# Segment softmax: overlapping the per-head exponentials with the write-back of the results, and moving the carry fix-up results to another buffer

A Trainium2 kernel in raw Bass, reviewed for correctness before it was run.

## The reference

~~~python
import numpy as np
import jax
import jax.numpy as jnp
def _softmax(x, axis=-1):
    return jax.nn.softmax(x, axis=axis)
def _gelu(x):
    return jax.nn.gelu(x, approximate=True)
def _silu(x):
    return jax.nn.silu(x)
def _sigmoid(x):
    return jax.nn.sigmoid(x)
def _layernorm(x, axis=-1, eps=1e-05):
    m = jnp.mean(x, axis=axis, keepdims=True)
    v = jnp.var(x, axis=axis, keepdims=True)
    return (x - m) / jnp.sqrt(v + eps)
def _scatter_add(tgt, idx, src, axis=0):
    return tgt.at[idx].add(src)
def _segment_sum(src, seg, n):
    return jax.ops.segment_sum(src, seg, n)
kernel_name = 'mk_gnn_resnorm_d2_gnn_r8_ada28f'
def setup_inputs(seed: int=0):
    np.random.seed(seed)
    _w = jnp.asarray
    def _rec_inputs():
        import jax
        import jax.numpy as jnp
        _gk = jax.random.key(seed)
        x = -0.0005121 + 1.001 * jax.random.normal(jax.random.fold_in(_gk, 1), (6250, 160), jnp.float32)
        _s = jax.random.randint(jax.random.fold_in(_gk, 2), (100000,), 0, 6250, jnp.int32)
        _d = jax.random.randint(jax.random.fold_in(_gk, 3), (100000,), 0, 6250, jnp.int32)
        _loop = jnp.arange(6250, dtype=jnp.int32)
        src = jnp.concatenate([_s, _d, _loop])
        dst = jnp.concatenate([_d, _s, _loop])
        _o = jnp.argsort(dst, stable=True)
        src = src[_o]
        dst = dst[_o]
        edge_attr_16 = jax.random.uniform(jax.random.fold_in(_gk, 12), (206250, 16), jnp.float32, 0.0, 1)
        edge_attr_4 = 0.000898722 + 1.00012 * jax.random.normal(jax.random.fold_in(_gk, 13), (206250, 4), jnp.float32)
        edge_attr_64 = 0.000152336 + 1.00009 * jax.random.normal(jax.random.fold_in(_gk, 14), (206250, 64), jnp.float32)
        return (x, src, dst, edge_attr_16, edge_attr_4, edge_attr_64)
    x, src, dst, edge_attr_16, edge_attr_4, edge_attr_64 = _rec_inputs()
    def _L0_gnn_setup():
        import jax, jax.numpy as jnp
        import numpy as np
        N, E = (2500, 40000)
        CS, CV = (64, 32)
        AS_, AV, H = (16, 8, 4)
        NB = 16
        SQRT3 = 1.7320508075688772
        SQRT2 = 1.4142135623730951
        EPS = 1e-05
        def _cg_tp(s, v, y0, y1, w_ss, w_sv, w_vs, w_vv0, w_vv1):
            out_s = jnp.concatenate([w_ss * s * y0[:, None], w_vv0 * (jnp.einsum('eci,ei->ec', v, y1) / SQRT3)], axis=-1)
            out_v = jnp.concatenate([(w_sv * s)[:, :, None] * y1[:, None, :], (w_vs * jnp.ones_like(v[..., 0]))[..., None] * v * y0[:, None, None], (w_vv1 * jnp.ones_like(v[..., 0]))[..., None] * (jnp.cross(v, y1[:, None, :]) / SQRT2)], axis=1)
            return (out_s, out_v)
        def _equiv_layernorm(s, v, gamma_s, beta_s, gamma_v):
            mu = jnp.mean(s, axis=-1, keepdims=True)
            var = jnp.var(s, axis=-1, keepdims=True)
            s_n = (s - mu) * jax.lax.rsqrt(var + EPS) * gamma_s + beta_s
            rms = jnp.sqrt(jnp.mean(jnp.sum(v * v, axis=-1), axis=-1, keepdims=True) + EPS)
            v_n = v / rms[..., None] * gamma_v[None, :, None]
            return (s_n, v_n)
        key = jax.random.key(seed)
        ks = jax.random.split(key, 26)
        def rn(k, shape, fan):
            return jax.random.normal(k, shape, jnp.float32) / np.sqrt(fan)
        D1S, D1V = (CS + CV, CS + 2 * CV)
        WN = 2 * CS + 3 * CV
        inp = {'node': jax.random.normal(ks[0], (N, CS + 3 * CV), jnp.float32), 'edge_index': jax.random.randint(ks[1], (2, E), 0, N, jnp.int64 if jax.config.jax_enable_x64 else jnp.int32), 'rbf': jax.random.uniform(ks[2], (E, NB), jnp.float32), 'rsh': jax.random.normal(ks[3], (E, 4), jnp.float32), 'gamma_s': jnp.ones((CS,), jnp.float32), 'beta_s': jnp.zeros((CS,), jnp.float32), 'gamma_v': jnp.ones((CV,), jnp.float32), 'Ws_src': rn(ks[4], (CS, CS), CS), 'Wv_src': rn(ks[5], (CV, CV), CV), 'Ws_dst': rn(ks[6], (CS, CS), CS), 'Wv_dst': rn(ks[7], (CV, CV), CV), 'W_rbf': rn(ks[8], (NB, WN), NB), 'W_alpha': rn(ks[9], (D1S, H * AS_), D1S), 'alpha_dot': rn(ks[10], (1, H, AS_), AS_), 'Ws_val': rn(ks[11], (D1S, CS), D1S), 'Wv_val': rn(ks[12], (D1V, CV), D1V), 'Wg': rn(ks[13], (CS, CV), CS), 'w2_ss': rn(ks[14], (CS,), 1), 'w2_sv': rn(ks[15], (CS,), 1), 'w2_vs': rn(ks[16], (CV,), 1), 'w2_vv0': rn(ks[17], (CV,), 1), 'w2_vv1': rn(ks[18], (CV,), 1), 'Ws_vlin': rn(ks[19], (D1S, H * AS_), D1S), 'Wv_vlin': rn(ks[20], (D1V, H * AV), D1V), 'Wps': rn(ks[21], (H * AS_, CS), H * AS_), 'Wpv': rn(ks[22], (H * AV, CV), H * AV)}
        return inp
    _L0_gnn_all = _L0_gnn_setup()
    _L0_gnn_in = {k: v for k, v in _L0_gnn_all.items() if k in ('gamma_s', 'beta_s', 'gamma_v', 'Ws_src', 'Wv_src', 'Ws_dst', 'Wv_dst', 'W_rbf', 'W_alpha', 'alpha_dot', 'Ws_val', 'Wv_val', 'Wg', 'w2_ss', 'w2_sv', 'w2_vs', 'w2_vv0', 'w2_vv1', 'Ws_vlin', 'Wv_vlin', 'Wps', 'Wpv')}
    del _L0_gnn_all
    def _L1_gnn_setup():
        import jax, jax.numpy as jnp
        import numpy as np
        N = 6250
        E = 62500
        MUL0 = 64
        MUL1 = 32
        DIM_KEY = 64
        WEIGHT_NUMEL = 64 + 64 + 32 + 32 + 32
        def _irreps_linear(s, v, w0, w1):
            so = s @ w0 * w0.shape[0] ** (-0.5)
            vo = jnp.einsum('nui,uv->nvi', v, w1) * w1.shape[0] ** (-0.5)
            return (so, vo)
        key = jax.random.key(seed)
        ks = jax.random.split(key, 12)
        x = jax.random.normal(ks[0], (N, MUL0 + 3 * MUL1), dtype=jnp.float32)
        edge_src = jax.random.randint(ks[1], (E,), 0, N, dtype=jnp.int32)
        edge_dst = jax.random.randint(ks[2], (E,), 0, N, dtype=jnp.int32)
        edge_query = jax.random.normal(ks[3], (E, DIM_KEY), dtype=jnp.float32)
        edge_sh = jax.random.normal(ks[4], (E, 4), dtype=jnp.float32)
        si_w0 = jax.random.normal(ks[5], (MUL0, MUL0), dtype=jnp.float32)
        si_w1 = jax.random.normal(ks[6], (MUL1, MUL1), dtype=jnp.float32)
        lin1_w0 = jax.random.normal(ks[7], (MUL0, MUL0), dtype=jnp.float32)
        lin1_w1 = jax.random.normal(ks[8], (MUL1, MUL1), dtype=jnp.float32)
        tp_weight = jax.random.normal(ks[9], (DIM_KEY, WEIGHT_NUMEL), dtype=jnp.float32)
        lin2_w0 = jax.random.normal(ks[10], (MUL0 + MUL1, MUL0), dtype=jnp.float32)
        lin2_w1 = jax.random.normal(ks[11], (MUL0 + MUL1, MUL1), dtype=jnp.float32)
        return {'x': x, 'edge_src': edge_src, 'edge_dst': edge_dst, 'edge_query': edge_query, 'edge_sh': edge_sh, 'si_w0': si_w0, 'si_w1': si_w1, 'lin1_w0': lin1_w0, 'lin1_w1': lin1_w1, 'tp_weight': tp_weight, 'lin2_w0': lin2_w0, 'lin2_w1': lin2_w1}
    _L1_gnn_all = _L1_gnn_setup()
    _L1_gnn_in = {k: v for k, v in _L1_gnn_all.items() if k in ('si_w0', 'si_w1', 'lin1_w0', 'lin1_w1', 'tp_weight', 'lin2_w0', 'lin2_w1')}
    del _L1_gnn_all
    return {'x': x, 'src': src, 'dst': dst, 'edge_attr_16': edge_attr_16, 'edge_attr_4': edge_attr_4, 'edge_attr_64': edge_attr_64, 'L0_gnn_gamma_s': _L0_gnn_in['gamma_s'], 'L0_gnn_beta_s': _L0_gnn_in['beta_s'], 'L0_gnn_gamma_v': _L0_gnn_in['gamma_v'], 'L0_gnn_Ws_src': _L0_gnn_in['Ws_src'], 'L0_gnn_Wv_src': _L0_gnn_in['Wv_src'], 'L0_gnn_Ws_dst': _L0_gnn_in['Ws_dst'], 'L0_gnn_Wv_dst': _L0_gnn_in['Wv_dst'], 'L0_gnn_W_rbf': _L0_gnn_in['W_rbf'], 'L0_gnn_W_alpha': _L0_gnn_in['W_alpha'], 'L0_gnn_alpha_dot': _L0_gnn_in['alpha_dot'], 'L0_gnn_Ws_val': _L0_gnn_in['Ws_val'], 'L0_gnn_Wv_val': _L0_gnn_in['Wv_val'], 'L0_gnn_Wg': _L0_gnn_in['Wg'], 'L0_gnn_w2_ss': _L0_gnn_in['w2_ss'], 'L0_gnn_w2_sv': _L0_gnn_in['w2_sv'], 'L0_gnn_w2_vs': _L0_gnn_in['w2_vs'], 'L0_gnn_w2_vv0': _L0_gnn_in['w2_vv0'], 'L0_gnn_w2_vv1': _L0_gnn_in['w2_vv1'], 'L0_gnn_Ws_vlin': _L0_gnn_in['Ws_vlin'], 'L0_gnn_Wv_vlin': _L0_gnn_in['Wv_vlin'], 'L0_gnn_Wps': _L0_gnn_in['Wps'], 'L0_gnn_Wpv': _L0_gnn_in['Wpv'], 'L1_gnn_si_w0': _L1_gnn_in['si_w0'], 'L1_gnn_si_w1': _L1_gnn_in['si_w1'], 'L1_gnn_lin1_w0': _L1_gnn_in['lin1_w0'], 'L1_gnn_lin1_w1': _L1_gnn_in['lin1_w1'], 'L1_gnn_tp_weight': _L1_gnn_in['tp_weight'], 'L1_gnn_lin2_w0': _L1_gnn_in['lin2_w0'], 'L1_gnn_lin2_w1': _L1_gnn_in['lin2_w1']}
def reference(x, src, dst, edge_attr_16, edge_attr_4, edge_attr_64, L0_gnn_gamma_s, L0_gnn_beta_s, L0_gnn_gamma_v, L0_gnn_Ws_src, L0_gnn_Wv_src, L0_gnn_Ws_dst, L0_gnn_Wv_dst, L0_gnn_W_rbf, L0_gnn_W_alpha, L0_gnn_alpha_dot, L0_gnn_Ws_val, L0_gnn_Wv_val, L0_gnn_Wg, L0_gnn_w2_ss, L0_gnn_w2_sv, L0_gnn_w2_vs, L0_gnn_w2_vv0, L0_gnn_w2_vv1, L0_gnn_Ws_vlin, L0_gnn_Wv_vlin, L0_gnn_Wps, L0_gnn_Wpv, L1_gnn_si_w0, L1_gnn_si_w1, L1_gnn_lin1_w0, L1_gnn_lin1_w1, L1_gnn_tp_weight, L1_gnn_lin2_w0, L1_gnn_lin2_w1):
    import jax
    import jax.numpy as jnp
    def _L0_gnn_ref(node, rbf, rsh, gamma_s, beta_s, gamma_v, Ws_src, Wv_src, Ws_dst, Wv_dst, W_rbf, W_alpha, alpha_dot, Ws_val, Wv_val, Wg, w2_ss, w2_sv, w2_vs, w2_vv0, w2_vv1, Ws_vlin, Wv_vlin, Wps, Wpv, edge_index):
        import jax, jax.numpy as jnp
        import numpy as np
        N, E = (2500, 40000)
        CS, CV = (64, 32)
        AS_, AV, H = (16, 8, 4)
        NB = 16
        SQRT3 = 1.7320508075688772
        SQRT2 = 1.4142135623730951
        EPS = 1e-05
        def _cg_tp(s, v, y0, y1, w_ss, w_sv, w_vs, w_vv0, w_vv1):
            out_s = jnp.concatenate([w_ss * s * y0[:, None], w_vv0 * (jnp.einsum('eci,ei->ec', v, y1) / SQRT3)], axis=-1)
            out_v = jnp.concatenate([(w_sv * s)[:, :, None] * y1[:, None, :], (w_vs * jnp.ones_like(v[..., 0]))[..., None] * v * y0[:, None, None], (w_vv1 * jnp.ones_like(v[..., 0]))[..., None] * (jnp.cross(v, y1[:, None, :]) / SQRT2)], axis=1)
            return (out_s, out_v)
        def _equiv_layernorm(s, v, gamma_s, beta_s, gamma_v):
            mu = jnp.mean(s, axis=-1, keepdims=True)
            var = jnp.var(s, axis=-1, keepdims=True)
            s_n = (s - mu) * jax.lax.rsqrt(var + EPS) * gamma_s + beta_s
            rms = jnp.sqrt(jnp.mean(jnp.sum(v * v, axis=-1), axis=-1, keepdims=True) + EPS)
            v_n = v / rms[..., None] * gamma_v[None, :, None]
            return (s_n, v_n)
        n = node.shape[0]
        e = rsh.shape[0]
        s = node[:, :CS]
        v = node[:, CS:].reshape(n, CV, 3)
        s_n, v_n = _equiv_layernorm(s, v, gamma_s, beta_s, gamma_v)
        src, dst = (edge_index[0], edge_index[1])
        msg_s = (s_n @ Ws_src)[src] + (s_n @ Ws_dst)[dst]
        msg_v = jnp.einsum('ncx,cd->ndx', v_n, Wv_src)[src] + jnp.einsum('ncx,cd->ndx', v_n, Wv_dst)[dst]
        y0, y1 = (rsh[:, 0], rsh[:, 1:4])
        w1 = rbf @ W_rbf
        m1_s, m1_v = _cg_tp(msg_s, msg_v, y0, y1, w1[:, :CS], w1[:, CS:2 * CS], w1[:, 2 * CS:2 * CS + CV], w1[:, 2 * CS + CV:2 * CS + 2 * CV], w1[:, 2 * CS + 2 * CV:])
        a = (m1_s @ W_alpha).reshape(e, H, AS_)
        a = jnp.where(a > 0, a, 0.2 * a)
        a = jnp.sum(a * alpha_dot, axis=-1, keepdims=True)
        amax = jax.ops.segment_max(a, dst, num_segments=n)
        amax = jnp.where(jnp.isfinite(amax), amax, 0.0)
        ex = jnp.exp(a - amax[dst])
        den = jax.ops.segment_sum(ex, dst, num_segments=n)
        alpha = ex / (den[dst] + 1e-16)
        val_s = m1_s @ Ws_val
        val_v = jnp.einsum('ecx,cd->edx', m1_v, Wv_val)
        val_v = val_v * jax.nn.sigmoid(val_s @ Wg)[..., None]
        val_s = jax.nn.sigmoid(val_s)
        m2_s, m2_v = _cg_tp(val_s, val_v, y0, y1, w2_ss, w2_sv, w2_vs, w2_vv0, w2_vv1)
        hs = (m2_s @ Ws_vlin).reshape(e, H, AS_)
        hv = jnp.einsum('ecx,cd->edx', m2_v, Wv_vlin).reshape(e, H, AV, 3)
        h = jnp.concatenate([hs, hv.reshape(e, H, AV * 3)], axis=-1)
        agg = jax.ops.segment_sum(alpha * h, dst, num_segments=n)
        agg_s = agg[:, :, :AS_].reshape(n, H * AS_)
        agg_v = agg[:, :, AS_:].reshape(n, H * AV, 3)
        out = node + jnp.concatenate([agg_s @ Wps, jnp.einsum('ncx,cd->ndx', agg_v, Wpv).reshape(n, CV * 3)], axis=-1)
        return out
    def _L1_gnn_ref(x, edge_src, edge_dst, edge_query, edge_sh, si_w0, si_w1, lin1_w0, lin1_w1, tp_weight, lin2_w0, lin2_w1):
        import jax, jax.numpy as jnp
        import numpy as np
        N = 6250
        E = 62500
        MUL0 = 64
        MUL1 = 32
        DIM_KEY = 64
        WEIGHT_NUMEL = 64 + 64 + 32 + 32 + 32
        def _irreps_linear(s, v, w0, w1):
            so = s @ w0 * w0.shape[0] ** (-0.5)
            vo = jnp.einsum('nui,uv->nvi', v, w1) * w1.shape[0] ** (-0.5)
            return (so, vo)
        n = x.shape[0]
        s_in = x[:, :MUL0]
        v_in = x[:, MUL0:].reshape(n, MUL1, 3)
        si_s, si_v = _irreps_linear(s_in, v_in, si_w0, si_w1)
        s_skip = jnp.concatenate([si_s, si_v.reshape(n, 3 * MUL1)], axis=1)
        h_s, h_v = _irreps_linear(s_in, v_in, lin1_w0, lin1_w1)
        es = h_s[edge_src]
        ev = h_v[edge_src]
        w = edge_query @ tp_weight
        w0, w1, w2a, w2b, w3 = (w[:, :64], w[:, 64:128], w[:, 128:160], w[:, 160:192], w[:, 192:224])
        sh_s = edge_sh[:, 0:1]
        sh_v = edge_sh[:, 1:4]
        out0 = w0 * es * sh_s
        out1 = (w1 * es)[:, :, None] * sh_v[:, None, :]
        out2 = 2.0 ** (-0.5) * (w2a * sh_s)[:, :, None] * ev + 0.5 * w2b[:, :, None] * jnp.cross(ev, sh_v[:, None, :])
        out3 = 3.0 ** (-0.5) * w3 * jnp.sum(ev * sh_v[:, None, :], axis=-1)
        edge_x = jnp.concatenate([out0, out1.reshape(-1, 3 * MUL0), out2.reshape(-1, 3 * MUL1), out3], axis=1)
        agg = jax.ops.segment_sum(edge_x, edge_dst, num_segments=n)
        a0 = agg[:, :64]
        a1 = agg[:, 64:256].reshape(n, 64, 3)
        a2 = agg[:, 256:352].reshape(n, 32, 3)
        a3 = agg[:, 352:384]
        scal = jnp.concatenate([a0, a3], axis=1) @ lin2_w0 * (MUL0 + MUL1) ** (-0.5)
        vec = jnp.einsum('nui,uv->nvi', jnp.concatenate([a1, a2], axis=1), lin2_w1) * (MUL0 + MUL1) ** (-0.5)
        conv_out = jnp.concatenate([scal, vec.reshape(n, 3 * MUL1)], axis=1)
        return s_skip + conv_out / 10.0
    edge_index = jnp.stack([src, dst])
    x = _layernorm(x + _L0_gnn_ref(x, edge_attr_16, edge_attr_4, L0_gnn_gamma_s, L0_gnn_beta_s, L0_gnn_gamma_v, L0_gnn_Ws_src, L0_gnn_Wv_src, L0_gnn_Ws_dst, L0_gnn_Wv_dst, L0_gnn_W_rbf, L0_gnn_W_alpha, L0_gnn_alpha_dot, L0_gnn_Ws_val, L0_gnn_Wv_val, L0_gnn_Wg, L0_gnn_w2_ss, L0_gnn_w2_sv, L0_gnn_w2_vs, L0_gnn_w2_vv0, L0_gnn_w2_vv1, L0_gnn_Ws_vlin, L0_gnn_Wv_vlin, L0_gnn_Wps, L0_gnn_Wpv, edge_index), axis=-1)
    x = _layernorm(x + _L1_gnn_ref(x, src, dst, edge_attr_64, edge_attr_4, L1_gnn_si_w0, L1_gnn_si_w1, L1_gnn_lin1_w0, L1_gnn_lin1_w1, L1_gnn_tp_weight, L1_gnn_lin2_w0, L1_gnn_lin2_w1), axis=-1)
    return x
_drawn_inputs = setup_inputs
def setup_inputs(seed=0):
    import zlib
    import numpy as np
    out = dict(_drawn_inputs(seed))
    spreads = {'L0_gnn_gamma_s': (1.0, 0.6), 'L0_gnn_beta_s': (0.0, 0.8), 'L0_gnn_gamma_v': (1.0, 0.6)}
    factors = {'L0_gnn_Wv_src': 2.714, 'L0_gnn_w2_vv1': 4.418}
    for name, (base, spread) in spreads.items():
        noise = np.random.default_rng([zlib.crc32(name.encode()), seed]).standard_normal(out[name].shape)
        drawn = base * np.exp(spread * noise) if base else spread * noise
        out[name] = jnp.asarray(drawn.astype(out[name].dtype))
    for name, factor in factors.items():
        out[name] = (out[name] * factor).astype(out[name].dtype)
    return out
~~~

## The kernel before

This version passed the check below.

Parts that the change does not touch are left out, as marked.

~~~python
from contextlib import ExitStack
import concourse.bass as bass
from concourse import mybir
import numpy as np
ALU = mybir.AluOpType
ACT = mybir.ActivationFunctionType
AX = mybir.AxisListType.X
F32 = mybir.dt.float32
I32 = mybir.dt.int32
P = 128
NODES = 6250
EDGES = 206250
CS, CV, H, AS, AV, NB = 64, 32, 4, 16, 8, 16
V3 = 3 * CV
C = CS + V3
BLOCKS = -(-NODES // P)
SUPER = -(-EDGES // 512) + (-(-EDGES // 512)) % 2
STEPS = SUPER + BLOCKS - 1
SCANG = -(-SUPER * 4 // P)
SCANT = SCANG * P
WY = 224
BIG = 1.5e38
FAR = 1 << 20
EPS = 1e-5
STEPS += STEPS % 2
LOADS = -(-STEPS // 8) * 8
PACK = [
# ... lines 28 to 36 left out
PLACE, PACKW = {}, 0
# ... lines 38 to 40 left out
FIRSTW = PLACE["iota"][1]
class At:
# ... lines 43 to 47 left out
    def __add__(self, d):
        return At(self.n + d, self.turn + (self.place + d) // self.size, (self.place + d) % self.size, self.size)
    def inside(self, count):
        return not isinstance(self.n, int) or 0 <= self.n < count
def loop(eng, body, first, last, count, size=8):
    lo = 8
    hi = (count - 8) // size * size
    for m in range(first, lo):
        body(At(m, m // size, m % size, size))
    with eng.Fori(lo // size, hi // size) as i:
# ... lines 58 to 64 left out
def gnn(nc, io):
    tab_src = nc.dram_tensor("tab_src", [BLOCKS * P, C], F32).ap()
    tab_dst = nc.dram_tensor("tab_dst", [BLOCKS * P, C], F32).ap()
    tab_conv = nc.dram_tensor("tab_conv", [BLOCKS * P, C], F32).ap()
    h_dram = nc.dram_tensor("h_dram", [SUPER, P, 4 * C], F32).ap()
    with ExitStack() as top:
        pack = top.enter_context(nc.sbuf_tensor("pack_sb", [P, PACKW], F32))
        nodes = top.enter_context(nc.sbuf_tensor("nodes", [P, BLOCKS, C], F32))
        block128 = top.enter_context(nc.sbuf_tensor("block128", [P, STEPS], F32))
        step_s = top.enter_context(nc.sbuf_tensor("step_s", [P, LOADS], I32))
        step_b = top.enter_context(nc.sbuf_tensor("step_b", [P, STEPS], I32))
        yy = top.enter_context(nc.sbuf_tensor("yy", [P, 4 * SUPER], F32))
        psum = top.enter_context(nc.psum_tensor("psum", [P, 8, 512], F32))
# ... lines 78 to 80 left out
        def w(name):
            rows, at, cols = PLACE[name]
            return pack[0:rows, at:at + cols]
        g["w"] = w
        attention_input(nc, g)
        with ExitStack() as mid:
            g["agg"] = mid.enter_context(nc.sbuf_tensor("agg0", [P, BLOCKS, C + H], F32))
            with ExitStack() as upper:
                g["alpha"] = upper.enter_context(nc.sbuf_tensor("alpha", [P, SCANT, H], F32))
                attention_edges(nc, g)
                g["dst_of"] = upper.enter_context(nc.sbuf_tensor("dst_of", [P, 4 * SUPER], I32))
                g["dst_in"] = upper.enter_context(nc.semaphore("dst_in"))
                segment_softmax(nc, g)
                attention_aggregate(nc, g)
            g["agg1"] = mid.enter_context(nc.sbuf_tensor("agg1", [P, BLOCKS, 384], F32))
# ... lines 96 to 99 left out
SEVENS = [(a, a + 7) for a in range(0, BLOCKS, 7)]
LATE0 = SEVENS[:-1] + [(42, 46), (46, 49)]
ARRIVALS = [(0, 3), (3, 7), (7, 21), (21, 49)]
def attention_input(nc, g):
# ... lines 104 to 108 left out
    with ExitStack() as ctx:
        def sb(name, shape, dt=F32):
            return ctx.enter_context(nc.sbuf_tensor(f"ai_{name}", shape, dt))
        def sem(name):
            return ctx.enter_context(nc.semaphore(f"ai_{name}"))
# ... lines 114 to 127 left out
        x_in = [sem(f"x_in{u}") for u in range(len(ARRIVALS))]
        chain, summed, multiplied, squared = sem("chain"), sem("summed"), sem("multiplied"), sem("squared")
        phase, rooted, turned, kept, mapped, evicted = (sem(x) for x in (
            "phase", "rooted", "turned", "kept", "mapped", "evicted"))
        stored = [sem("stored0"), sem("stored1")]
        b_t, b_o = banks[0:2], banks[2:6]
        chunk_of = [c for c, (a, z) in enumerate(EARLY0) for _ in range(a, z)]
        rows = [t.rearrange("(b p) c -> p b c", p=P) for t in tables]
        with nc.Block() as block:
            @block.sync
            def _(sp):
# ... lines 139 to 141 left out
                sp.dma_start(yraw[:, :, :], io["yall"]).then_inc(y_in, 16)
                for c, (a, z) in enumerate(EARLY0):
                    cut = (a + z + 1) // 2
                    for lo, hi in ((a, cut), (cut, z)):
# ... lines 146 to 152 left out
            def _(act):
# ... lines 154 to 160 left out
                act.wait_ge(early, 32)
                for c, (a, z) in enumerate(EARLY0):
                    for b in range(a, z):
                        act.wait_ge(turned, b + 1)
# ... lines 165 to 180 left out
            def _(dve):
                links = [0]
                def link(ins):
                    links[0] += 1
                    ins.then_inc(chain, 1)
                    dve.wait_ge(chain, links[0])
                def norm(c, p):
                    a, z = EARLY0[c]
# ... lines 189 to 194 left out
                    if p == 0:
                        for u, (lo, hi) in enumerate(ARRIVALS):
                            if lo <= a < hi:
                                dve.wait_ge(x_in[u], 16)
# ... lines 199 to 204 left out
                    elif p == 2:
                        wait(dve, rooted, c)
                        dve.tensor_tensor(sn, s, mean1[:, 0:n].unsqueeze(2).to_broadcast([P, n, CS]), ALU.subtract)
                        ins = dve.tensor_scalar(var1[:, 1, 0:n], var[:, 1, 0:n], 1.0 / CV, EPS, ALU.mult, ALU.add)
                    elif p == 3:
# ... lines 210 to 225 left out
                for c in range(4):
                    ins = dve.tensor_scalar(begun[:, c, :], w("count"), start2[:, c:c + 1], None, ALU.is_ge)
                ins.then_inc(chain, 1)
                links[0] += 1
                for p in range(8):
                    norm(0, p)
                dve.wait_ge(summed, 1)
                link(dve.tensor_copy(s_f[:, :], banks[6][:, 0:STEPS]))
                link(dve.tensor_tensor(b_f[:, :], w("count"), s_f[:, :], ALU.subtract))
                dve.tensor_scalar(g["block128"][:, :], b_f[:, :], float(P), None, ALU.mult)
                dve.tensor_copy(g["step_s"][:, 0:STEPS], s_f[:, :])
                dve.memset(g["step_s"][:, STEPS:LOADS], 0)
                dve.tensor_scalar(g["step_b"][:, :], b_f[:, :], float(BLOCKS - 1), None, ALU.min)
                for c, (a, z) in enumerate(EARLY0):
                    n = z - a
                    for b in range(a, z):
# ... lines 242 to 244 left out
                        elif b == a:
# ... lines 246 to 251 left out
                            dots_of = w("adot").rearrange("p (h a) -> p h a", a=18)[:, :, 0:AS]
                            dve.tensor_scalar(dots_of, dots_of, 0.8, None, ALU.mult).then_inc(chain, 1)
                            links[0] += 1
                        elif b == a + 1:
# ... lines 256 to 260 left out
                        elif b == a + 2:
                            dve.wait_ge(multiplied, 1)
                            dve.wait_ge(chain, links[0])
                            dve.tensor_scalar(w("m1_0")[:, 136:168], banks[7][:, 0:32], w("k1_0"), None, ALU.mult)
                            heads = w("m1_0")[:, 0:72].rearrange("p (h a) -> p h a", a=18)
                            dve.tensor_tensor(dotw[:, :].rearrange("p (h a) -> p h a", a=AS), heads[:, :, 0:AS], dots_of, ALU.mult)\
                                .then_inc(chain, 1)
                            links[0] += 1
                        elif b == a + 3:
                            dve.wait_ge(chain, links[0])
                            dve.tensor_reduce(dots[:, :], dotw[:, :].rearrange("p (h a) -> p h a", a=AS), AX, ALU.add)\
                                .then_inc(chain, 1)
                            links[0] += 1
                        elif b == a + 4:
                            dve.wait_ge(chain, links[0])
                            for at, const in ((AS, 0.25), (AS + 1, -0.25)):
                                dve.tensor_scalar(heads[:, :, at], dots[:, :], const, None, ALU.mult)
# ... lines 278 to 282 left out
            def _(pe):
                pe.wait_ge(chain, 4)
                for c in range(4):
                    ins = pe.matmul(banks[6][:, 0:STEPS], w("ones"), begun[:, c, :], start=(c == 0), stop=(c == 3))
# ... lines 287 to 305 left out
def attention_edges(nc, g):
    w, psum, banks, io = g["w"], g["psum"], g["banks"], g["io"]
    with ExitStack() as ctx:
        def sb(name, shape, dt=F32):
            return ctx.enter_context(nc.sbuf_tensor(f"ae_{name}", shape, dt))
        def sem(name):
            return ctx.enter_context(nc.semaphore(f"ae_{name}"))
# ... lines 313 to 322 left out
        cross, dot = sb("cross", [P, 4, 3, CV]), sb("dot", [P, 4, CV])
        first = [sb(f"first{u}", [P, 4, 352]) for u in range(2)]
        mapped = [sb(f"mapped{u}", [P, 4, 200]) for u in range(2)]
        spare = g["agg"][:, :, :].rearrange("p b c -> p (b c)")
        gated = [spare[:, 1664 * u:1664 * u + 1664].rearrange("p (k b c) -> p k b c", k=4, c=CV) for u in range(4)]
        second = [sb(f"second{u}", [P, 4, 256]) for u in range(2)]
        scored, bent = sb("scored", [P, 4, 72]), sb("bent", [P, 4, CV])
        logit = [sb(f"logit{u}", [P, 16]) for u in range(2)]
        path2 = sb("path2", [P, 4, V3])
        values = [sb(f"values{u}", [P, 4, P]) for u in range(2)]
# ... lines 333 to 355 left out
        def comps(x):
            return x.rearrange("p k (x c) -> p k x c", c=CV)
        def last(x, count):
            return min(x, count * SUPER) if isinstance(x, int) else x
        with nc.Block() as block:
            @block.sync
# ... lines 362 to 405 left out
            def _(dve):
# ... lines 407 to 410 left out
                def cyclic(y5, d):
                    return y5[:, :, d:d + 3].unsqueeze(3).to_broadcast(three)
                def body(m):
                    t = m
                    if t.inside(SUPER):
# ... lines 416 to 420 left out
                        wait(dve, rest_done, t.n - 2)
                        for d, out in enumerate((diag[:, :, :, :], plus[:, :, :, :], minus)):
                            ins = dve.tensor_tensor(out, v, cyclic(ya, d), ALU.mult)
                        ins.then_inc(outer_done, 1)
# ... lines 425 to 433 left out
                    if t.inside(SUPER):
                        dve.wait_ge(outer_done, t.n + 1)
                        wait(dve, first_done, t.n)
                        dve.tensor_tensor(cross[:, :, 2::-2, :], plus[:, :, 0:2, :], minus[:, :, 1:3, :], ALU.subtract)
                        dve.tensor_tensor(cross[:, :, 1, :], plus[:, :, 2, :], minus[:, :, 0, :], ALU.subtract).then_inc(cross_done, 1)
                    t = m + 1
                    if t.inside(SUPER):
# ... lines 441 to 448 left out
                    if t.inside(SUPER):
                        out = first[t.slot]
                        wait(dve, bent_done, t.n - 2)
                        dve.tensor_reduce(dot[:, :, :], diag[:, :, :, :].rearrange("p k x c -> p k c x"), AX, ALU.add)\
# ... lines 453 to 466 left out
                    if t.inside(SUPER):
# ... lines 468 to 472 left out
                        dve.wait_ge(dot_done, last(t.n + 3, 1))
                        for d, out in enumerate((diag[:, :, 0:3, :], plus[:, :, :, :], minus)):
                            dve.tensor_tensor(out, here[:, :, 0:6:2, :], cyclic(yb, d), ALU.mult)
                        dve.wait_ge(yy_kept, t.n + 1)
# ... lines 477 to 496 left out
                    if t.inside(SUPER):
# ... lines 498 to 501 left out
                        dve.tensor_tensor(gated[t.slot4][:, :, 9:12:2, :], plus[:, :, 0:2, :], minus[:, :, 1:3, :],
                                          ALU.subtract)
                        dve.tensor_tensor(rest[:, :, 0:CV], plus[:, :, 2, :], minus[:, :, 0, :], ALU.subtract)
                        dve.tensor_reduce(dot[:, :, :], diag[:, :, :, :].rearrange("p k x c -> p k c x"), AX, ALU.add).then_inc(rest_done, 1)
                    t = m + -4
# ... lines 507 to 526 left out
                    if t.inside(SUPER):
                        dve.wait_ge(scored_done, t.n + 1)
                        wait(dve, logit_kept, t.n - 1)
                        dve.tensor_reduce(logit[t.slot][:, :], scored[:, :, :].rearrange("p k (h a) -> p (k h) a", a=18), AX, ALU.add)\
                            .then_inc(logit_done, 1)
                loop(dve, body, -1, SUPER + 4, SUPER, 4)
            @block.tensor
            def _(pe):
                def turn(t, b):
                    lo, rows = P * b, V3 if b == 2 else P
                    for k in range(4):
                        ins = pe.transpose(b_t[b % 2][0:rows, P * k:P * k + P], first[t.slot][:, k, lo:lo + rows], w("ident"))
                    ins.then_inc(pe_turned, 1)
                def turn2(t, b):
# ... lines 541 to 613 left out
            def _(act):
                def keep_maps(t, half):
# ... lines 616 to 618 left out
                    act.activation(gated[t.slot4][:, ks, 8:13:2, :], comps(b_m[:, :, 72:168]), ACT.Sigmoid)
                    act.activation(mapped[t.slot][:, ks, 72:200], b_m[:, :, 168:296], ACT.Copy).then_inc(mapped_kept, 1)
                def keep1(t, b):
                    rows = V3 if b == 2 else P
                    act.wait_ge(pe_turned, 3 * t.n + b + 1)
                    act.activation(first_t[b][0:rows, :], b_t[b % 2][0:rows, :], ACT.Copy).then_inc(kept, 1)
                def keep2(t, b):
                    act.wait_ge(pe_turned2, 3 * t.n + b + 1)
                    act.activation(second_t[b][:, :], b_t[(b + 1) % 2][:, :], ACT.Copy).then_inc(kept2, 1)
                def keep_values(t, half):
                    ks = slice(2 * half, 2 * half + 2)
                    act.wait_ge(pe_values, 2 * t.n + half + 1)
                    act.activation(values[t.slot][:, ks, :], b_h[:, :, 0:P], ACT.Copy)
                    act.activation(hout[t.slot4][:, ks, 0:CS], b_h[:, :, P:192], ACT.Copy).then_inc(values_kept, 1)
                def body(m):
                    t = m + -1
# ... lines 635 to 656 left out
                    if t.inside(SUPER):
                        wait(act, pe_values, 2 * t.n)
                        keep2(t, 0)
                        act.wait_ge(logit_done, t.n + 1)
                        act.activation(g["alpha"][:, bass.ds(4 * t.n, 4), :].rearrange("p k h -> p (k h)"), logit[t.slot][:, :], ACT.Copy)\
                            .then_inc(logit_kept, 1)
                    t = m + -1
                    if t.inside(SUPER):
                        wait(act, outer2_done, t.n - 1)
                        act.activation(yy[t.slot][:, :], g["yy"][:, bass.ds(4 * t.n, 4)], ACT.Copy).then_inc(yy_kept, 1)
                    t = m + -3
                    if t.inside(SUPER):
# ... lines 669 to 684 left out
                loop(act, body, 0, SUPER + 4, SUPER, 4)
def segment_softmax(nc, g):
    w, banks, io, alpha = g["w"], g["banks"], g["io"], g["alpha"]
    with ExitStack() as ctx:
        def sb(name, shape, dt=F32):
            return ctx.enter_context(nc.sbuf_tensor(f"sm_{name}", shape, dt))
        def sem(name):
            return ctx.enter_context(nc.semaphore(f"sm_{name}"))
        logit = sb("logit", [P, H, SCANT])
        forward = sb("forward", [P, H, SCANT])
        backward = alpha[:, :, :].rearrange("p t h -> p (t h)").rearrange("p (h t) -> p h t", h=H)
        dst = [sb(f"dst{i}", [P, SCANT], I32) for i in range(3)]
        gate = sb("gate", [P, 2, SCANT])
        whole4 = sb("whole4", [P, 2, H])
        reach = g["agg"][:, :, :].rearrange("p b c -> p (b c)")[:, 0:2 * SCANT].rearrange("p (d t) -> p d t", d=2)
        ends = sb("ends", [P, 2, H])
        rows = sb("rows", [H, 2, 2, P])
        carry = sb("carry", [H, 2, P + 2])
        first = sb("first", [P, 2, H])
        loaded, turned, kept, chain, ended, swapped, carried, returned, shifted, exped, back, back_kept = (
            sem(x) for x in ("loaded", "turned", "kept", "chain", "ended", "swapped", "carried", "returned",
                             "shifted", "exped", "back", "back_kept"))
        groups = [(h, j, min(4, SCANG - 4 * j)) for h in range(H) for j in range(-(-SCANG // 4))]
        by_group = alpha[:, :, :].rearrange("p (q g) h -> p h g q", g=SCANG)
        with nc.Block() as block:
            @block.sync
            def _(sp):
                for i in range(3):
                    sp.dma_start(dst[i][:, :], io["dst3"][i]).then_inc(loaded, 16)
                sp.dma_start(g["dst_of"][:, :], io["dst_of"]).then_inc(g["dst_in"], 16)
            @block.tensor
            def _(pe):
                for n, (h, j, cnt) in enumerate(groups):
                    wait(pe, kept, n - 3)
                    for i in range(cnt):
                        ins = pe.transpose(banks[n % 4][:, P * i:P * i + P], by_group[:, h, 4 * j + i, :], w("ident"))
                    ins.then_inc(turned, 1)
                for d in range(2):
                    pe.wait_ge(ended, d + 1)
                    pe.transpose(banks[4][0:H, 0:P], ends[:, d, :], w("ident"))
                    pe.transpose(banks[4][0:H, P:2 * P], whole4[:, d, :], w("ident")).then_inc(swapped, 1)
                    pe.wait_ge(carried, d + 1)
                    pe.transpose(banks[5][:, 0:H], carry[0:H, d, 2 * d:2 * d + P], w("ident")[0:H, 0:H]).then_inc(returned, 1)
                for n, (h, j, cnt) in enumerate(groups):
                    pe.wait_ge(exped, h + 1)
                    wait(pe, back_kept, n - 3)
                    for i in range(cnt):
                        at = P * (4 * j + i)
                        ins = pe.transpose(banks[n % 4][:, P * i:P * i + P], logit[:, h, at:at + P], w("ident"))
                    ins.then_inc(back, 1)
            @block.scalar
            def _(act):
                for n, (h, j, cnt) in enumerate(groups):
                    act.wait_ge(turned, n + 1)
                    act.activation(logit[:, h, 512 * j:512 * j + P * cnt], banks[n % 4][:, 0:P * cnt], ACT.Copy).then_inc(kept, 1)
                for h in range(H):
                    act.wait_ge(shifted, h + 1)
                    act.activation(logit[:, h, :], logit[:, h, :], ACT.Exp).then_inc(exped, 1)
                for n, (h, j, cnt) in enumerate(groups):
                    act.wait_ge(back, n + 1)
                    act.activation(by_group[:, h, 4 * j:4 * j + cnt, :],
                                   banks[n % 4][:, 0:P * cnt].rearrange("p (g q) -> p g q", q=P), ACT.Copy).then_inc(back_kept, 1)
            @block.vector
            def _(dve):
                links = [0]
                def link(ins):
                    links[0] += 1
                    ins.then_inc(chain, 1)
                    dve.wait_ge(chain, links[0])
                dve.memset(carry[:, :, :], -BIG)
                dve.wait_ge(loaded, 48)
                for d in range(2):
                    ins = dve.tensor_tensor(gate[:, d, :], dst[0][:, :], dst[1 + d][:, :], ALU.is_equal)
                link(ins)
                link(dve.tensor_scalar(gate[:, :, :], gate[:, :, :], 2 * BIG, -BIG, ALU.mult, ALU.add))
                def flip(x, d):
                    return x[:, ::-1] if d else x
                for d in range(2):
                    ins = dve.tensor_tensor_scan(flip(reach[:, d, :], d), flip(gate[:, d, :], d), flip(gate[:, d, :], d),
                                                 BIG, ALU.min, ALU.min)
                link(ins)
                for d, at in ((0, SCANT - 1), (1, 0)):
                    ins = dve.tensor_copy(whole4[:, d, :], reach[:, d, at:at + 1].to_broadcast([P, H]))
                link(ins)
                def scan(d, out, data, h):
                    return dve.tensor_tensor_scan(flip(out[:, h, :], d), flip(gate[:, d, :], d), flip(data[:, h, :], d),
                                                  -BIG, ALU.min, ALU.max)
                def carry_over(d):
                    dve.wait_ge(swapped, d + 1)
                    link(dve.tensor_copy(rows[:, d, :, :], banks[4][0:H, 0:2 * P].rearrange("p (a q) -> p a q", a=2)))
                    dve.tensor_tensor_scan(flip(carry[:, d, 1:P + 1], d), flip(rows[:, d, 1, :], d), flip(rows[:, d, 0, :], d),
                                           -BIG, ALU.min, ALU.max).then_inc(carried, 1)
                def take(d):
                    dve.wait_ge(returned, d + 1)
                    link(dve.tensor_copy(first[:, d, :], banks[5][:, 0:H]))
                def reached(d, h):
                    return dve.scalar_tensor_tensor(backward[:, h, :], reach[:, d, :], first[:, d, h:h + 1], backward[:, h, :],
                                                    ALU.min, ALU.max)
                dve.wait_ge(kept, len(groups))
                for h in range(H):
                    ins = scan(0, forward, logit, h)
                link(ins)
                dve.tensor_copy(ends[:, 0, :], forward[:, :, SCANT - 1]).then_inc(ended, 1)
                for h in range(H):
                    ins = scan(1, backward, forward, h)
                    if h == 0:
                        carry_over(0)
                    elif h == 1:
                        take(0)
                link(ins)
                dve.tensor_copy(ends[:, 1, :], backward[:, :, 0]).then_inc(ended, 1)
                dve.wait_ge(ended, 2)
                for h in range(H):
                    ins = reached(0, h)
                    if h == 0:
                        carry_over(1)
                    elif h == 1:
                        take(1)
                link(ins)
                for h in range(H + 1):
                    if h < H:
                        reached(1, h).then_inc(chain, 1)
                        links[0] += 1
                    if h:
                        dve.wait_ge(chain, links[0] - (1 if h < H else 0))
                        dve.tensor_tensor(logit[:, h - 1, :], logit[:, h - 1, :], backward[:, h - 1, :], ALU.subtract)\
                            .then_inc(shifted, 1)
def step_loads(sp, at, table, free, loads):
    s = sp.value_load(table[0:1, bass.ds(at.n, 1)], min_val=0, max_val=SUPER - 1)
    for sem, value in free:
        wait(sp, sem, value)
    for out, src, sem in loads:
        sp.dma_start(out, src[bass.ds(s, 1)].rearrange("a p c -> (a p) c")).then_inc(sem, 16)
def eight(nc, kind, table, at, most):
    _, values = nc.values_load_multi_w_load_instructions(table[0:1, bass.ds(at.n, 8)], engines=[kind], min_val=0, max_val=most)
    return values
def attention_aggregate(nc, g):
    w, banks, io, agg, dst_of = g["w"], g["banks"], g["io"], g["agg"], g["dst_of"]
    W = C + H
    ENG = mybir.EngineType
    with ExitStack() as ctx:
        def sb(name, shape, dt=F32):
            return ctx.enter_context(nc.sbuf_tensor(f"ag_{name}", shape, dt))
        def sem(name):
            return ctx.enter_context(nc.semaphore(f"ag_{name}"))
        val = [sb(f"val{u}", [P, 4, C]) for u in range(8)]
        exval = [sb(f"exval{u}", [P, 4, W]) for u in range(4)]
        wide = [sb(f"wide{u}", [P, 4, 3 * H]) for u in range(4)]
        hot = [sb(f"hot{u}", [P, 4, P]) for u in range(4)]
        ends = [sb(f"ends{u}", [P, 4]) for u in range(4)]
        loaded = [sem(f"loaded{u}") for u in range(8)]
        zeroed, hot_done, scalars_done, vectors_done, ex_done, summed, added = (sem(x) for x in (
            "zeroed", "hot_done", "scalars_done", "vectors_done", "ex_done", "summed", "added"))
        iota = banks[4][:, 0:P]
        shares = [banks[5 + u][:, 0:4 * H].rearrange("p (k h) -> p k h", k=4) for u in range(2)]
        with nc.Block() as block:
            @block.sync
            def _(sp):
                s = []
                def body(t):
                    if t.slot8 == 0:
                        s[:] = eight(nc, ENG.SP, g["step_s"], t, SUPER - 1)
                    wait(sp, scalars_done, t.n - 7)
                    wait(sp, vectors_done, t.n - 7)
                    sp.dma_start(val[t.slot8][:, :, :].rearrange("p k c -> p (k c)"),
                                 g["h_dram"][bass.ds(s[t.slot8], 1)].rearrange("a p c -> (a p) c")).then_inc(loaded[t.slot8], 16)
                loop(sp, body, 0, STEPS, STEPS)
            @block.gpsimd
            def _(pool):
                def body(t):
                    pool.wait_ge(loaded[t.slot8], 16 * (t.eighth + 1))
                    wait(pool, summed, t.n - 3)
                    pool.wait_ge(ex_done, t.n + 1)
                    pool.tensor_tensor(exval[t.slot4][:, :, CS:C].rearrange("p k (x c) -> p k x c", c=AV),
                                       val[t.slot8][:, :, CS:C].rearrange("p k (x c) -> p k x c", c=AV),
                                       wide[t.slot4][:, :, :].unsqueeze(3).to_broadcast([P, 4, 3 * H, AV]), ALU.mult)\
                        .then_inc(vectors_done, 1)
                loop(pool, body, 0, STEPS, STEPS)
            @block.scalar
            def _(act):
                act.wait_ge(g["dst_in"], 16)
                def body(t):
# ... lines 867 to 870 left out
                    wait(act, summed, t.n - 3)
                    act.activation(ends[t.slot4][:, :], dst_of[:, bass.ds(4 * s, 4)], ACT.Copy)
                    act.activation(shares[t.slot], ex, ACT.Copy)
                    act.activation(wide[t.slot4][:, :, :].rearrange("p k (x h) -> p k x h", h=H),
                                   ex.unsqueeze(2).to_broadcast([P, 4, 3, H]), ACT.Copy)
                    act.activation(exval[t.slot4][:, :, C:W], ex, ACT.Copy).then_inc(ex_done, 1)
                loop(act, body, 0, STEPS, STEPS)
            @block.vector
# ... lines 879 to 916 left out
def attention_output(nc, g):
    w, banks, agg, nodes = g["w"], g["banks"], g["agg"], g["nodes"]
    LAG = 14
    with ExitStack() as ctx:
        def sb(name, shape):
            return ctx.enter_context(nc.sbuf_tensor(f"ao_{name}", shape, F32))
        def sem(name):
            return ctx.enter_context(nc.semaphore(f"ao_{name}"))
# ... lines 925 to 937 left out
        with nc.Block() as block:
            @block.sync
            def _(sp):
                for c, (a, z) in enumerate(SEVENS):
                    for lo, hi in ((a, a + 4), (a + 4, z)):
                        sp.wait_ge(tabled, hi)
# ... lines 944 to 951 left out
            def _(dve):
# ... lines 953 to 965 left out
                def norm(c, p):
# ... lines 967 to 975 left out
                    elif p == 2:
                        ins = dve.tensor_tensor(x, x, mean1[:, :].unsqueeze(2).to_broadcast(spread), ALU.subtract)
                    elif p == 3:
                        ins = dve.tensor_tensor(square[:, :, :], x, x, ALU.mult)
# ... lines 980 to 1050 left out
            def _(act):
                for m in range(BLOCKS + LAG + 1):
                    b = m
                    if b < BLOCKS:
                        act.wait_ge(u_turned, b + 1)
                        wait(act, u_mapped, b - 1)
                        act.activation(feat_u[b % 2][:, :, :].rearrange("p i q -> p (i q)"), bt_u[b % 2][0:V3, 0:2 * P], ACT.Copy)\
                            .then_inc(u_kept, 1)
                    b = m - LAG
                    if 0 <= b < BLOCKS:
                        act.wait_ge(t_turned, b + 1)
                        wait(act, t_mapped, b - 1)
                        act.activation(feat_t[b % 2][:, :, :].rearrange("p i q -> p (i q)"), bt_t[b % 2][0:V3, 0:2 * P], ACT.Copy)\
                            .then_inc(t_kept, 1)
                    b = m - LAG - 1
                    if 0 <= b < BLOCKS:
                        c = b // 7
                        act.wait_ge(t_mapped, b + 1)
                        if b % 7 == 0:
                            wait(act, stored[c % 2], 32 * (c // 2))
                        act.activation(out[c % 2][:, b % 7, :], bo_t[b % 2][:, 0:C], ACT.Copy).then_inc(tabled, 1)
                    c = (m - 10) // 7
                    if m % 7 == 3 and 0 <= c < len(SEVENS):
                        act.wait_ge(phase, 8 * c + 6)
                        act.activation(dev[:, :], var1[:, :], ACT.Sqrt).then_inc(rooted, 1)
def conv_edges(nc, g):
    w, psum, banks, io, agg = g["w"], g["psum"], g["banks"], g["io"], g["agg1"]
    WW = 224
    with ExitStack() as ctx:
        def sb(name, shape, dt=F32):
            return ctx.enter_context(nc.sbuf_tensor(f"ce_{name}", shape, dt))
        def sem(name):
            return ctx.enter_context(nc.semaphore(f"ce_{name}"))
# ... lines 1084 to 1107 left out
        def comps(x):
            return x.rearrange("p k (x c) -> p k x c", c=CV)
        with nc.Block() as block:
            @block.sync
# ... lines 1112 to 1130 left out
            def _(dve):
# ... lines 1132 to 1134 left out
                def body(m):
# ... lines 1136 to 1162 left out
                    if t.inside(STEPS):
                        dve.wait_ge(outer_done, t.n + 1)
                        wait(dve, prod_done, t.n)
                        dve.tensor_tensor(cross[:, :, 2::-2, :], plus[:, :, 0:2, :], minus[:, :, 1:3, :], ALU.subtract)
                        dve.tensor_tensor(cross[:, :, 1, :], plus[:, :, 2, :], minus[:, :, 0, :], ALU.subtract).then_inc(cross_done, 1)
                        dve.tensor_reduce(dot[:, :, :], diag[:, :, :, :].rearrange("p k x c -> p k c x"), AX, ALU.add).then_inc(dot_done, 1)
                    t = m + 1
# ... lines 1170 to 1227 left out
def conv_output(nc, g):
    w, banks, agg, nodes, io = g["w"], g["banks"], g["agg1"], g["nodes"], g["io"]
    with ExitStack() as ctx:
        def sb(name, shape):
            return ctx.enter_context(nc.sbuf_tensor(f"co_{name}", shape, F32))
        def sem(name):
            return ctx.enter_context(nc.semaphore(f"co_{name}"))
# ... lines 1235 to 1241 left out
        with nc.Block() as block:
            @block.sync
            def _(sp):
                for c, (a, z) in enumerate(LATE0):
                    sp.wait_ge(phase[c % 2], 8 * (c // 2) + 8)
                    sp.dma_start(io["out"][:, a:z, :], nodes[:, a:z, :]).then_inc(stored, 16)
                sp.wait_ge(stored, 16 * len(LATE0))
            @block.vector
            def _(dve):
                def norm(c, p):
# ... lines 1252 to 1262 left out
                    elif p == 2:
                        ins = dve.tensor_tensor(x, x, mean1[u][:, 0:n].unsqueeze(2).to_broadcast(spread), ALU.subtract)
                    elif p == 3:
                        ins = dve.tensor_tensor(square[u][:, 0:n, :], x, x, ALU.mult)
# ... lines 1267 to 1276 left out
                for m in range(1, BLOCKS + 7):
                    b = m - 1
                    if b < BLOCKS:
                        dve.wait_ge(mapped, b + 1)
                        dve.tensor_tensor(nodes[:, b, :], nodes[:, b, :], b_o[b % 4][:, 0:C], ALU.add).then_inc(added, 1)
                    for c, (_, z) in enumerate(LATE0):
                        if m == z:
                            norm(c, 0)
# ... lines 1285 to 1313 left out
            def _(act):
                for m in range(BLOCKS + 6):
                    if m < BLOCKS:
                        act.wait_ge(turned, m + 1)
                        wait(act, mapped, m - 3)
                        act.activation(feat[m % 4][:, :, :].rearrange("p i q -> p (i q)"), b_t[m % 4][:, 0:3 * P], ACT.Copy)\
                            .then_inc(kept, 1)
                    for c, (_, z) in enumerate(LATE0):
                        if m == z + 4:
                            act.wait_ge(phase[c % 2], 8 * (c // 2) + 6)
                            act.activation(dev[c % 2][:, 0:z - LATE0[c][0]], var1[c % 2][:, 0:z - LATE0[c][0]], ACT.Sqrt).then_inc(rooted, 1)
def component_major(a):
    return np.concatenate([a[..., :CS], a[..., CS:].reshape(*a.shape[:-1], CV, 3).swapaxes(-1, -2).reshape(*a.shape[:-1], V3)], -1)
def lay_pack(i):
    W = {name: np.zeros((rows, cols), np.float32) for name, rows, cols in PACK}
# ... lines 1329 to 1358 left out
    W["r2_0"][:, 0] = np.concatenate([L0["w2_vv1"], np.tile(L0["w2_vs"], 3)])
# ... lines 1360 to 1381 left out
    for name, (rows, at, cols) in PLACE.items():
        out[0:rows, at:at + cols] = W[name].reshape(rows, cols)
    return out
def lay_inputs(i):
    E = SUPER * 512
# ... lines 1387 to 1405 left out
    query = query.transpose(0, 1, 3, 2).reshape(SUPER, P, 256)
    return dict(
        pack=lay_pack(i), x=x, eidx=eidx, ey6=ey6, ey8=ey8, sdst=sdst, dst3=dst3,
        rin=np.concatenate([left, right], 2), yall=y.reshape(4 * SUPER, P, 4).transpose(1, 0, 2),
        query=query, dst_of=dst.reshape(4 * SUPER, P).T)
def kernel(**inputs):
# ... lines 1412 to 1417 left out
    for name, a in lay_inputs(inputs).items():
        a = _np.ascontiguousarray(a)
        arrays[f"in_{name}"] = a
        io[name] = nc.dram_tensor(f"in_{name}", a.shape, _mybir.dt.from_np(a.dtype), kind="ExternalInput").ap()
    io["out"] = nc.dram_tensor("out_nodes", (P, BLOCKS, C), F32, kind="ExternalOutput").ap()
# ... lines 1423 to 1425 left out
    got = got.transpose(1, 0, 2).reshape(BLOCKS * P, C)[:NODES]
    return _np.concatenate([got[:, :CS], got[:, CS:].reshape(NODES, 3, CV).swapaxes(1, 2).reshape(NODES, V3)], 1)
~~~

## The change

The Scalar engine used to finish the exponentials of all four heads before it copied any transposed result back into `alpha`. The change interleaves the two: after the exponential of head h it copies back head h-1, so that Tensor transposes and Scalar copies overlap Vector's remaining work. The segment maximum after the carry fix-up now lands in `forward` rather than in `backward`. This leaves `alpha`, whose storage `backward` shares, free for the early write-back.

~~~diff
--- before.py
+++ after.py
@@ -736,15 +736,21 @@
             def _(act):
                 for n, (h, j, cnt) in enumerate(groups):
                     act.wait_ge(turned, n + 1)
                     act.activation(logit[:, h, 512 * j:512 * j + P * cnt], banks[n % 4][:, 0:P * cnt], ACT.Copy).then_inc(kept, 1)
+                def give_back(h):
+                    for n, (of, j, cnt) in enumerate(groups):
+                        if of == h:
+                            act.wait_ge(back, n + 1)
+                            act.activation(by_group[:, h, 4 * j:4 * j + cnt, :],
+                                           banks[n % 4][:, 0:P * cnt].rearrange("p (g q) -> p g q", q=P), ACT.Copy)\
+                                .then_inc(back_kept, 1)
                 for h in range(H):
                     act.wait_ge(shifted, h + 1)
                     act.activation(logit[:, h, :], logit[:, h, :], ACT.Exp).then_inc(exped, 1)
-                for n, (h, j, cnt) in enumerate(groups):
-                    act.wait_ge(back, n + 1)
-                    act.activation(by_group[:, h, 4 * j:4 * j + cnt, :],
-                                   banks[n % 4][:, 0:P * cnt].rearrange("p (g q) -> p g q", q=P), ACT.Copy).then_inc(back_kept, 1)
+                    if h:
+                        give_back(h - 1)
+                give_back(H - 1)
             @block.vector
             def _(dve):
                 links = [0]
                 def link(ins):
@@ -776,10 +782,10 @@
                                            -BIG, ALU.min, ALU.max).then_inc(carried, 1)
                 def take(d):
                     dve.wait_ge(returned, d + 1)
                     link(dve.tensor_copy(first[:, d, :], banks[5][:, 0:H]))
-                def reached(d, h):
-                    return dve.scalar_tensor_tensor(backward[:, h, :], reach[:, d, :], first[:, d, h:h + 1], backward[:, h, :],
+                def reached(d, data, h):
+                    return dve.scalar_tensor_tensor(forward[:, h, :], reach[:, d, :], first[:, d, h:h + 1], data[:, h, :],
                                                     ALU.min, ALU.max)
                 dve.wait_ge(kept, len(groups))
                 for h in range(H):
                     ins = scan(0, forward, logit, h)
@@ -794,21 +800,21 @@
                 link(ins)
                 dve.tensor_copy(ends[:, 1, :], backward[:, :, 0]).then_inc(ended, 1)
                 dve.wait_ge(ended, 2)
                 for h in range(H):
-                    ins = reached(0, h)
+                    ins = reached(0, backward, h)
                     if h == 0:
                         carry_over(1)
                     elif h == 1:
                         take(1)
                 link(ins)
                 for h in range(H + 1):
                     if h < H:
-                        reached(1, h).then_inc(chain, 1)
+                        reached(1, forward, h).then_inc(chain, 1)
                         links[0] += 1
                     if h:
                         dve.wait_ge(chain, links[0] - (1 if h < H else 0))
-                        dve.tensor_tensor(logit[:, h - 1, :], logit[:, h - 1, :], backward[:, h - 1, :], ALU.subtract)\
+                        dve.tensor_tensor(logit[:, h - 1, :], logit[:, h - 1, :], forward[:, h - 1, :], ALU.subtract)\
                             .then_inc(shifted, 1)
 def step_loads(sp, at, table, free, loads):
     s = sp.value_load(table[0:1, bass.ds(at.n, 1)], min_val=0, max_val=SUPER - 1)
     for sem, value in free:
~~~

## The check

The check is the build for the chip, then a run in the instruction-level simulator with its race detector on. The run must end, and the outputs must be finite and agree with the reference within bounds. The ways it can end:

A. it passes
B. a data race: two accesses to the same memory (SBUF, PSUM or DRAM) that nothing orders, a PSUM bank conflict among them
C. a semaphore race: a wait that different increments can meet, or an increment or clear that is not ordered with a wait and can change what the wait sees
D. deadlock or hang: instructions wait on each other for ever, whether the build finds the cycle, the simulator stops, or the run times out
E. NaN or inf turns up in an output or on the way
F. wrong values: finite, but they differ from the reference by more than the check allows
G. a read of memory that was never written or still holds another tile's data, or an access out of bounds
H. the build refuses the kernel: no space, an operand or instruction that the hardware rules do not allow, or a check of the builder such as low-precision accumulation
I. the chip stops the program with an error

## The review, before the run

Sizes: SUPER is 404, SCANG is 13 and SCANT is 1664. `groups` therefore holds 16 entries, four per head with counts 4, 4, 4, 1, and n = 4h + j.

**`alpha` / `backward` (least trusted).** `backward` is the storage of `alpha` seen as `(h t)`, while `by_group` writes it with a stride of H. One head's write-back therefore dirties the `backward` rows of every head.
- The first such write is `give_back(0)`. It follows `act.wait_ge(shifted, h + 1)` with h = 1, so `shifted` is at least 2.
- Vector's last reads of `backward` are the four `reached(0, backward, h)`. The `link(ins)` after that loop waits on `chain` for the fourth, and the earlier three precede it on the same in-order engine.
- Only then do `reached(1, forward, h)` and the subtracts that raise `shifted` issue, and both now use `forward` alone.
- The copy from `backward[:, :, 0]` into `ends` is closed by `dve.wait_ge(ended, 2)`.
- Tensor's first-phase reads of `by_group` end before `kept` reaches 16, and Vector waits for that before any scan.

With the old `reached`, this interleaving would have raced. The move to `forward` removes that.

**`forward`.** `reached(0, ...)` now overwrites it. Its earlier readers are the reverse scans, closed by `link(ins)`, and the copy `ends[:, 0, :]`, closed by `dve.wait_ge(ended, 2)`. `reached(1, forward, h)` reads and writes the same elements at the same indices, as the old in-place form did on `backward`. It starts after the linked end of the first loop. The subtract waits for `links[0] - 1`, or `links[0]` on the last trip, which covers `reached(1, forward, h-1)`.

**`logit`.** Vector subtracts head h, then Scalar takes the exponential after `shifted`, then Tensor transposes after `exped`. Work that overlaps is on different heads, which are disjoint contiguous rows. The write-back does not touch `logit`.

**PSUM banks 0-3.** Tensor writes group n after `wait(pe, back_kept, n - 3)`, so group n-4 has left that bank. Scalar reads group n after `back >= n + 1`. Banks that are in use together differ. The first-phase copies come before the first `exped` in Scalar's program, so Tensor's reuse of the banks is ordered. Vector reads only banks 4 and 5.

**Deadlock.** Groups 0-3 need only `exped >= 1` and no `back_kept`.
- Scalar runs exp 0, exp 1, then `give_back(0)`, which waits for `back` 1 to 4. Tensor can supply those after exp 0.
- Groups 4-7 need `exped >= 2` and `back_kept` 1 to 4, which `give_back(0)` supplies.
- In general, group 4h+3 needs `back_kept >= 4h`, the end of `give_back(h-1)`. That step precedes exp h+1 and waits only for groups of head h-1.
- Before the last head, Scalar also waits for `shifted`. After `take(1)` Vector waits only on its own `chain`, so it always advances.
- The closing `give_back(H - 1)` drains groups 12-15.

**Counts.** `back` and `back_kept` both total 16, as before, because each group matches `of == h` once and in ascending n. `shifted` and `exped` total 4. Each semaphore has one incrementing engine, and the `chain` count is unchanged.

**Numerics.** The values are max(min(reach1, first1), max(min(reach0, first0), scan)), the same expression as before. The exponentials and the layout written to `alpha` are the same. By the Trainium skill's page "ScalarE: Activation LUTs", copy is in every table set, so mixing Exp and Copy is safe.

**Build rules.** Shapes, dtypes and start partitions match the old calls. There is no new allocation. `forward` is fully written by `scan(0, ...)` before any read.

**Block exit.** `attention_aggregate` reads `alpha` in a later block, so moving the copies within this block does not expose it.

Every suspicion is closed by a wait in the code. What remains is how the detector treats the strided `alpha` writes, but no other engine touches `alpha` while they run.

Chances: A 0.95, B 0.025, C 0.005, D 0.005, E 0.002, F 0.008, G 0.002, H 0.002, I 0.001.

Forecast: A

## The result

The version passed the check.

## An earlier try

An earlier version of this change failed with a data race:

~~~text
RaceCondition: Single-core race (core 0)
WRITE(alpha) without proper synchronization with prior op READ(alpha) which is DVE instruction #11526, but this WRITE is only synchronized with DVE instructions through #11524.
Prior Instruction I-6316 : DVE TensorTensor wait:S[sm_chain]>=14 out=[dt.float32@sm_logit_set+3328:[[6656, 128], [1, 1664]]] in=[dt.float32@sm_logit_set+3328:[[6656, 128], [1, 1664]], dt.float32@alpha_set+3328:[[6656, 128], [1, 1664]]] op=AluOpType.subtract  update:S[sm_shifted]++1
Current Instruction I-6224 : ACT Activation wait:S[sm_back]>=1 out=[dt.float32@alpha_set:[[6656, 128], [4, 4], [52, 128]]] in=[dt.float32@psum_set:[[4096, 128], [1, 512]], 0, 1, 0] func=ActivationFunctionType.Copy  update:S[sm_back_kept]++1
~~~

From that version to this one:

~~~diff
--- before.py
+++ after.py
@@ -777,49 +777,49 @@
                                                   -BIG, ALU.min, ALU.max)
                 def carry_over(d):
                     dve.wait_ge(swapped, d + 1)
                     link(dve.tensor_copy(rows[:, d, :, :], banks[4][0:H, 0:2 * P].rearrange("p (a q) -> p a q", a=2)))
                     dve.tensor_tensor_scan(flip(carry[:, d, 1:P + 1], d), flip(rows[:, d, 1, :], d), flip(rows[:, d, 0, :], d),
                                            -BIG, ALU.min, ALU.max).then_inc(carried, 1)
                 def take(d):
                     dve.wait_ge(returned, d + 1)
                     link(dve.tensor_copy(first[:, d, :], banks[5][:, 0:H]))
-                def reached(d, h):
-                    return dve.scalar_tensor_tensor(backward[:, h, :], reach[:, d, :], first[:, d, h:h + 1], backward[:, h, :],
+                def reached(d, data, h):
+                    return dve.scalar_tensor_tensor(forward[:, h, :], reach[:, d, :], first[:, d, h:h + 1], data[:, h, :],
                                                     ALU.min, ALU.max)
                 dve.wait_ge(kept, len(groups))
                 for h in range(H):
                     ins = scan(0, forward, logit, h)
                 link(ins)
                 dve.tensor_copy(ends[:, 0, :], forward[:, :, SCANT - 1]).then_inc(ended, 1)
                 for h in range(H):
                     ins = scan(1, backward, forward, h)
                     if h == 0:
                         carry_over(0)
                     elif h == 1:
                         take(0)
                 link(ins)
                 dve.tensor_copy(ends[:, 1, :], backward[:, :, 0]).then_inc(ended, 1)
                 dve.wait_ge(ended, 2)
                 for h in range(H):
-                    ins = reached(0, h)
+                    ins = reached(0, backward, h)
                     if h == 0:
                         carry_over(1)
                     elif h == 1:
                         take(1)
                 link(ins)
                 for h in range(H + 1):
                     if h < H:
-                        reached(1, h).then_inc(chain, 1)
+                        reached(1, forward, h).then_inc(chain, 1)
                         links[0] += 1
                     if h:
                         dve.wait_ge(chain, links[0] - (1 if h < H else 0))
-                        dve.tensor_tensor(logit[:, h - 1, :], logit[:, h - 1, :], backward[:, h - 1, :], ALU.subtract)\
+                        dve.tensor_tensor(logit[:, h - 1, :], logit[:, h - 1, :], forward[:, h - 1, :], ALU.subtract)\
                             .then_inc(shifted, 1)
 def step_loads(sp, at, table, free, loads):
     s = sp.value_load(table[0:1, bass.ds(at.n, 1)], min_val=0, max_val=SUPER - 1)
     for sem, value in free:
         wait(sp, sem, value)
     for out, src, sem in loads:
         sp.dma_start(out, src[bass.ds(s, 1)].rearrange("a p c -> (a p) c")).then_inc(sem, 16)
 def eight(nc, kind, table, at, most):
     _, values = nc.values_load_multi_w_load_instructions(table[0:1, bass.ds(at.n, 8)], engines=[kind], min_val=0, max_val=most)
~~~

## Which parts matter

Each of these was run through the same check:

- the change without its part at lines 743 to 746 (from `for n, (h, j, cnt) in enumerate(groups):`) of the kernel before: passed the check

## Why

The place that decided the outcome is the storage that `alpha` and `backward` share. `by_group` writes one head with a stride of four elements. Group 0's write in the race message has the pattern `[[6656, 128], [4, 4], [52, 128]]`, so its offsets run from 0 to 127·52 + 12 = 6616. That range crosses the 1664-element `backward` rows of all four heads. A write-back of head 0 is therefore safe only once Vector has finished with every row of `backward`.

In the kernel before, the write-back loop stood after all four exponentials. The last of these waits for `shifted` 4, so every subtract was done. The change moves the first write-back to just after the exponential of head 1, where Scalar has waited only for `shifted` 2.

Vector's order in the last loop, with r for `reached(1, ...)` and s for the subtract, is r0, r1, s0, r2, s1, r3, s2, s3. `shifted` 2 is s1, so r3, s2 and s3 may still lie ahead. The earlier try kept them on `backward`, and the tool caught exactly this. Scalar's first write was ordered only through Vector instruction 11524, while 11526 reads `alpha`. That reader is s2:
- its offset 3328 is 2·1664, which is head 2;
- its `S[sm_chain]>=14` fits eleven links before the loop, with r0, r1 and r2 raising `chain` to 12, 13 and 14, and s2 waiting for `links[0] - 1`.

In this version the last reads of `backward` are the four `reached(0, backward, h)`. All of them precede s1 in Vector's order, and `link(ins)` closes that loop before r0 starts. Everything later uses `forward`: `reached(1, forward, h)` and `logit[:, h - 1, :], forward[:, h - 1, :], ALU.subtract`.

Four versions meet the same check:
- neither the interleaving nor the move (the kernel before): passed;
- the move with the old trailing loop (the run with lines 743 to 746 restored): passed;
- the interleaving without the move (the earlier try): race;
- both: passed.

So the move passes alone, and the interleaving as written races without it.

`forward` itself is free when it is overwritten. The reverse scans that read it are closed by `link(ins)`, and the copy into `ends[:, 0, :]` by `dve.wait_ge(ended, 2)`.

Small slips, not run:
- If `reached(0, ...)` wrote `forward` and `reached(1, ...)` read `backward`, the first direction's carry would be dropped and the values would be wrong. r3 would also still read `backward` after s1.
- If `reached(0, ...)` stayed in place on `backward` and only `reached(1, ...)` wrote `forward`, r3's read would still be unordered against the write-back.

The banks hold through `wait(pe, back_kept, n - 3)`. Group n enters a bank only after group n-4 has been copied out, and `give_back` keeps n ascending, so the counts mean the same groups as before. There is no cycle. Exponential h itself waits only on `shifted`, the write-backs ahead of it in Scalar's order are of heads up to h-2, whose exponentials are already done, and in the last loop Vector waits only on its own `chain`. Tensor can therefore always get `exped`, and Scalar gets `back` in turn.

The evidence does not settle whether the overlap saves time; no timing is shown.

## On a chip

The pass says nothing about speed on a chip, and nothing shown measures it. Numerical agreement on hardware would need its own comparison. The ordering rests on explicit semaphore waits in the code and on each engine's program order: `link(ins)`, for one, waits only for the last instruction of its loop.

## The review in hindsight

The forecast was right. The deciding step was seeing that "One head's write-back therefore dirties the `backward` rows of every head", then finding Vector's last use of `backward` and comparing it with `shifted` 2. The sentence "With the old `reached`, this interleaving would have raced" is exactly what the earlier try showed.

One statement is too broad: that Vector waits for `kept` "before any scan". The two scans into `reach` are issued before `dve.wait_ge(kept, len(groups))`. They do not touch `alpha`, so the conclusion stands; the claim holds for the scans into `forward` and `backward`.

## What to carry to other kernels

When a write is moved earlier, list every later access to the whole storage, not just to the view the write uses. Two views with different strides can make one head's write touch every head's rows. Compare the count the writer has really waited for with the place of the last reader or writer in its engine's order, as the race message does here. If any remain beyond that point, make the moved write wait for them or move them to another buffer, and check that this buffer's own earlier readers and writers are ordered before its new use.
